# A change to a kernel

A Trainium2 kernel in Tile. Each change is traced through the code before it is run; then its result is given, and at the end why.

## The inputs

From the reference program:

~~~python
kernel_name = 'mk_cond_resid_d1_seqx_r4_1c5ae6'
~~~

The reference program's inputs, by name, type and shape:

~~~text
x: float32 [128, 64, 256]
cond_1024: float32 [128, 256]
L0_cond_w_q: float32 [256, 256]
L0_cond_b_q: float32 [256]
L0_cond_w_k: float32 [256, 256]
L0_cond_b_k: float32 [256]
L0_cond_w_v: float32 [256, 256]
L0_cond_b_v: float32 [256]
L0_cond_w_o: float32 [256, 256]
L0_cond_b_o: float32 [256]
L0_cond_w_f1: float32 [256, 1024]
L0_cond_b_f1: float32 [1024]
L0_cond_w_f2: float32 [1024, 256]
L0_cond_b_f2: float32 [256]
L0_cond_w_ada: float32 [256, 1536]
L0_cond_b_ada: float32 [1536]
~~~

## The kernel

This version passes the check below. Parts that the changes do not touch are left out, as marked.

~~~python
import collections
import heapq
import math
from contextlib import ExitStack
import concourse.bass as bass
import concourse.tile as tile
from concourse import mybir
from concourse.masks import make_identity
from concourse._compat import with_exitstack
F32 = mybir.dt.float32
AF = mybir.ActivationFunctionType
ALU = mybir.AluOpType
AX = mybir.AxisListType
MAXT = 0.9999899864196777
A = math.atanh(MAXT)
# ... lines 16 to 18 left out
SCL = 2.0**-16
RSCL = 2.0**-8
# ... lines 21 to 31 left out
        self.ap, self.tag, self.bufs, self.space = ap, tag, bufs, space
        self.psum = space == "psum"
# ... lines 34 to 38 left out
class Plan:
# ... lines 40 to 42 left out
        self.key = 0
        self.hold = {}
        self.span_, self.share = 2.6, 0.65
        self.filler, self.fill, self.fill_tag = None, (0.0, 0.0), (None, 0)
        self.open = None
    def tile(self, pool, shape, tag, name, bufs, dtype=F32, space="sbuf"):
        ap = pool.tile(shape, dtype, tag=tag, name=name, bufs=bufs)
        b = Buf(ap, tag, bufs, space)
        self.byname[ap.tensor.name] = b
        t = self.tags.setdefault(tag, [])
        b.seq = len(t)
        t.append(b)
        return ap
# ... lines 56 to 68 left out
    def add(self, ways, ins, outs, reserve=(), nbytes=0):
# ... lines 70 to 79 left out
        op.ways, op.eng, op.key, op.nbytes = ways, ways[0][0], (self.key, len(self.ops)), nbytes
        op.deps, op.bufs, op.n, op.fn = set(), [], len(self.ops), None
        seen = set()
        for ap, write in [(a, False) for a in ins] + [(a, True) for a in outs]:
# ... lines 84 to 105 left out
    def group(self, eng, reserve=()):
        plan = self
        class G:
            def __enter__(self):
                plan.open = [eng, [], 0.0, [], [], 0.0]
            def __exit__(self, *a):
                e, fns, occ, ins, outs, lat = plan.open
                plan.open = None
                plan.add([(e, lambda: [f() for f in fns], occ, lat, False)], ins, outs, reserve)
        return G()
    def run(self):
# ... lines 117 to 146 left out
        now, done, dma = 0.0, 0, 0.0
        recent = collections.deque()
        order = []
        def room(o):
# ... lines 151 to 159 left out
        while done < len(ops):
            progress = False
            for e in engines:
# ... lines 163 to 188 left out
                if pick is None:
                    tag, bufs = self.fill_tag
# ... lines 191 to 235 left out
                if o.nbytes:
                    dma = max(dma, now + 2.2) + o.nbytes / 250e3
# ... lines 238 to 259 left out
            while events and events[0][0] <= now + 1e-9:
                _, _, kind, o = heapq.heappop(events)
# ... lines 262 to 288 left out
    def _dve(self, fn, n, rate, ins, lock, more=0.0):
        return ("DVE", fn, 0.068 + n / rate + more, 0.115, lock and not self._ps(*ins))
    def _pool(self, fn, occ):
        return ("POOL", fn, occ, 0.11, True)
    def _act_way(self, fn, n, more=0.0):
        return ("ACT", fn, 0.095 + n / 1240.0 + more, 0.13, False)
    def ts(self, out, in0, s1, s2=None, op0=ALU.mult, op1=None, eng="DVE"):
        n = self._n(out)
        ptr = [s for s in (s1, s2) if not isinstance(s, (int, float, type(None)))]
        kw = {} if op1 is None else {"op1": op1}
        ways = []
        for e in eng.split("/"):
            if e == "DVE":
                rate = 960.0 if self._ps(in0, out) else 1330.0
                fn = lambda: self.nc.vector.tensor_scalar(out, in0, s1, s2, op0, **kw)
                ways.append(self._dve(fn, n, rate, [in0, out], True, 0.025 * len(ptr) * (n > 64)))
            elif e == "POOL":
                if op1 is None:
                    fn = lambda: self.nc.gpsimd.tensor_scalar(out, in0, s1, 1.0, op0, ALU.mult)
                else:
                    fn = lambda: self.nc.gpsimd.tensor_scalar(out, in0, s1, s2, op0, op1)
                ways.append(self._pool(fn, 0.16 + n / 700.0))
            else:
                assert op0 == ALU.mult and op1 in (None, ALU.add)
                if op1 is None:
                    fn2 = lambda: self.nc.scalar.activation(out, in0, AF.Copy, scale=s1)
                else:
                    fn2 = lambda: self.nc.scalar.activation(out, in0, AF.Identity, scale=s1, bias=s2)
                ways.append(self._act_way(fn2, n, 0.08 * len(ptr)))
        self.add(ways, [in0] + ptr, [out])
    def tt(self, out, a, b, op, eng="DVE"):
        n = self._n(out)
        ways = []
        for e in eng.split("/"):
            if e == "DVE":
                fn = lambda: self.nc.vector.tensor_tensor(out, a, b, op)
                ways.append(self._dve(fn, n, 960.0, [a, b], True))
            else:
                fn2 = lambda: self.nc.gpsimd.tensor_tensor(out, a, b, op)
                ways.append(self._pool(fn2, 0.1 + n / 465.0))
        self.add(ways, [a, b], [out])
    def stt(self, out, a, s, b, op0, op1, accum=None):
        n = self._n(out)
        ptr = [] if isinstance(s, (int, float)) else [s]
        fn = lambda: self.nc.vector.scalar_tensor_tensor(
            out, a, s, b, op0, op1, **({} if accum is None else {"accum_out": accum})
        )
        more = 0.05 * len(ptr) * (n > 64) + (0.0 if accum is None else 0.07)
        self.add(
            [self._dve(fn, n, 960.0, [a, b], True, more)], [a, b] + ptr, [out] + ([] if accum is None else [accum])
        )
# ... lines 340 to 342 left out
    def reduce(self, out, a):
        fn = lambda: self.nc.vector.tensor_reduce(out, a, AX.X, ALU.add)
        self.add([self._dve(fn, self._n(a), 960.0, [a], False)], [a], [out])
    def copy(self, out, a, eng="DVE"):
        n = self._n(out)
        ways = []
        for e in eng.split("/"):
            if e == "DVE":
                rate = 960.0 if self._ps(a) else 1330.0
                ways.append(self._dve(lambda: self.nc.vector.tensor_copy(out, a), n, rate, [a], True))
            else:
                ways.append(self._act_way(lambda: self.nc.scalar.activation(out, a, AF.Copy), n))
        self.add(ways, [a], [out])
    def bn(self, out, a):
        self.add([self._dve(lambda: self.nc.vector.bn_stats(out, a), self._n(a), 960.0, [a], False)], [a], [out])
    def act(self, out, a, func, scale=1.0, bias=None, accum=None):
        n = self._n(out)
        ptr = [s for s in (scale, bias) if s is not None and not isinstance(s, (int, float))]
        kw = {}
        if bias is not None:
            kw["bias"] = bias
        if accum is not None:
            kw["accum_out"] = accum
        fn = lambda: self.nc.scalar.activation(out, a, func, scale=scale, **kw)
        more = 0.05 * len(ptr) + (0.11 if accum is not None else 0.0)
# ... lines 368 to 374 stand in the diff
        self.add([("PE", lambda: self.nc.tensor.transpose(out, a, ident), 0.112, 0.2, False)], [a, ident], [out])
    def dmas(self, pairs, nbytes):
        fn = lambda: [self.nc.sync.dma_start(out=o, in_=i) for o, i in pairs]
        self.add([("SP", fn, 0.5 * len(pairs), 0.0, False)], [i for _, i in pairs], [o for o, _ in pairs], nbytes=nbytes)
    def dma(self, out, in_, nbytes, after=None):
        fn = lambda: self.nc.sync.dma_start(out=out, in_=in_)
        self.add([("SP", fn, 0.5, 0.0, False)], [in_], [out], nbytes=nbytes)
        if after is not None:
            self.ops[-1].deps.add(after)
        return self.ops[-1]
@with_exitstack
def kernel_body(
    ctx: ExitStack,
# ... lines 388 to 397 left out
    b_o: bass.AP,
    w_f1: bass.AP,
    b_f1: bass.AP,
    w_f2: bass.AP,
    b_f2: bass.AP,
    w_ada: bass.AP,
    b_ada: bass.AP,
    out: bass.AP,
):
    nc = tc.nc
    P = 128
    B, S, D = x.shape
    H = 16
    HD = D // H
# ... lines 412 to 421 stand in the diff
    sm = ctx.enter_context(tc.tile_pool(name="sm", bufs=2))
    dr = ctx.enter_context(tc.tile_pool(name="dr", bufs=1, space=bass.MemoryType.DRAM))
    ps = ctx.enter_context(tc.tile_pool(name="ps", bufs=4, space=bass.MemoryType.PSUM))
    pl = Plan(nc, tc)
    def T(shape, tag, name, bufs=2):
        return pl.tile(wk, shape, tag, name, bufs)
    def C(shape, name):
        return pl.tile(const, shape, name, name, 1)
# ... lines 430 to 438 stand in the diff
    ones = C([P, 1], "ones")
    nc.vector.memset(ones, 1.0)
    onesP = C([P, P], "onesP")
    nc.vector.memset(onesP, 1.0)
# ... lines 443 to 485 stand in the diff
        sm_, df, sv = sc("sm"), sc("df"), sc("sv")
        pl.tt(sm_, st[:, :, 1], st[:, :, 4], ALU.add)
        pl.tt(df, st[:, :, 1], st[:, :, 4], ALU.subtract)
        pl.tt(sv, st[:, :, 2], st[:, :, 5], ALU.add)
        s2 = sc("s2")
        pl.tt(s2, sm_, sm_, ALU.mult)
        pl.tt(df, df, df, ALU.mult)
        pl.stt(sv, df, D / 4.0, sv, ALU.mult, ALU.add)
        pl.stt(vv, s2, D / 4.0, sv, ALU.mult, ALU.add)
        m, rn = sc("m"), sc("rn")
        pl.ts(m, vv, EPS2, SCL, ALU.max, ALU.mult)
        rsqrt_core(rn, m, tag + "rn", room)
        nn, l1, l2, c, mm_, z = sc("nn"), sc("l1"), sc("l2"), sc("c"), sc("mm"), sc("z")
        pl.stt(nn, m, RSCL / SCL, rn, ALU.mult, ALU.mult)
        pl.ts(mm_, m, 1.0 / SCL, SMALL * SMALL, ALU.mult, ALU.min)
        pl.ts(nn, nn, MAXT, None, ALU.min)
        pl.ts(z, mm_, 1.0 / 11, None, ALU.mult)
        pl.act(l1, nn, AF.Ln, scale=1.0, bias=ones)
        pl.act(l2, nn, AF.Ln, scale=-1.0, bias=ones)
        for k in range(4, 0, -1):
            pl.stt(z, z, 1.0 / (2 * k + 1), mm_, ALU.add, ALU.mult)
        pl.tt(l1, l1, l2, ALU.subtract)
        pl.stt(l1, l1, 0.5 * RSCL, rn, ALU.mult, ALU.mult)
        pl.stt(z, z, 1.0, l1, ALU.add, ALU.subtract)
        pl.stt(z, nn, SMALL, z, ALU.is_lt, ALU.mult)
        pl.tt(c, z, l1, ALU.add)
        q, rq = sc("q"), sc("rq")
        pl.tt(q, c, c, ALU.mult)
        pl.stt(q, q, 1.0 / D, sv, ALU.mult, ALU.mult)
        pl.ts(q, q, LN_EPS, None, ALU.add)
# ... lines 516 to 526 stand in the diff
        pl.tt(m, m, p2, ALU.mult)
        pl.ts(m, m, TANH_M, None, ALU.min)
        a_, b_ = TANH_A, TANH_B
        k, d = sc("k"), sc("d")
        pl.stt(k, m, a_[1] / a_[0], m, ALU.add, ALU.mult)
        pl.stt(d, m, b_[1] / b_[0], m, ALU.add, ALU.mult)
        for c in a_[2:6]:
            pl.stt(k, k, c / a_[0], m, ALU.add, ALU.mult)
        pl.stt(d, d, b_[2] / b_[0], m, ALU.add, ALU.mult)
        pl.ts(d, d, b_[3] / b_[0], b_[0] / a_[0], ALU.add, ALU.mult)
        rd = sc("rd")
        pl.recip(rd, d)
        pl.stt(k, k, a_[6] / a_[0], rd, ALU.add, ALU.mult)
        pl.tt(k, k, f, ALU.mult)
        pl.stt(k, r[:, 1, :], RSCL, k, ALU.mult, ALU.min)
        y2, xy = sc("y2"), sc("xy")
        pl.tt(y2, k, k, ALU.mult)
        pl.tt(y2, y2, p2, ALU.mult)
        pl.tt(xy, k, xpd, ALU.mult)
        t1, den = sc("t1"), sc("den")
        pl.stt(t1, xy, 2.0, y2, ALU.mult, ALU.add)
        pl.tt(den, x2, y2, ALU.mult)
        pl.stt(den, xy, 2.0, den, ALU.mult, ALU.add)
        pl.ts(den, den, 1.0, EPS, ALU.add, ALU.max)
        rq = sc("rq")
        pl.recip(rq, den)
        a, b = sc("a", 2), sc("b", 2)
        pl.stt(a, t1, 1.0, rq, ALU.add, ALU.mult)
        pl.stt(b, x2, 1.0, k, ALU.subtract, ALU.mult)
        pl.stt(b, b, -1.0, rq, ALU.mult, ALU.mult)
        return a, b
# ... lines 558 to 568 stand in the diff
    pl.dma(bada[0], b_ada[0:512].partition_broadcast(P), 256 * KB)
# ... lines 570 to 576 stand in the diff
    cols = [slice(k * D, (k + 1) * D) for k in range(3)]
    pl.dmas([(wqkv[:, :, c], w.rearrange("(c p) f -> p c f", p=P)) for c, w in zip(cols, (w_q, w_k, w_v))], 768 * KB)
    pl.dmas([(bqkv[:, c], b.partition_broadcast(P)) for c, b in zip(cols, (b_q, b_k, b_v))], 384 * KB)
    for c in range(2):
        behind.append(pl.dma(wada[1][c], w_ada[c * P : (c + 1) * P, 512 : 6 * D], 512 * KB))
    for n in (1, 2):
        behind.append(pl.dma(bada[n], b_ada[n * 512 : (n + 1) * 512].partition_broadcast(P), 256 * KB))
    condT = T([P, 2, B], "kT", "condT", 1)
    cps = bank("cps")
    with pl.group("PE"):
        for c in range(2):
            pl.tr(cps[:, c * B : (c + 1) * B], cond_sb[:, c * P : (c + 1) * P], ident)
    pl.copy(condT.rearrange("p c b -> p (c b)"), cps[:, : 2 * B])
    parts = {}
    for k0, nk in ((0, 2), (2, 1), (3, 2), (5, 1)):
        parts[k0] = pl.tile(dr, [B, nk * D], f"ada_d{k0}", f"ada_d{k0}", 1)
    for n in range(3):
        aps = bank(f"aps{n}")
        with pl.group("PE"):
            for c in range(2):
                w = wada[0][c] if n == 0 else wada[1][c][:, (n - 1) * 512 : n * 512]
                pl.mm(aps, condT[:, c, :], w, c == 0, c == 1)
        for h in range(2):
            k = 2 * n + h
            part = slice(h * D, (h + 1) * D)
            one = 1.0 if k in (1, 4) else 0.0
            pl.stt(ada[n][:, part], aps[:, part], one, bada[n][:, part], ALU.add, ALU.add)
            if k in (1, 2, 4, 5):
                k0 = k - 1 if k in (1, 4) else k
                lo = max(0, k0 - 2 * n) * D
                if k in (1, 2, 5):
                    wrote = pl.dma(parts[k0], ada[n][:, lo : (h + 1) * D], (k - k0 + 1) * 128 * KB)
                else:
                    pl.dma(parts[3][:, 0:D], ada[1][:, D : 2 * D], 128 * KB)
# ... lines 611 to 624 stand in the diff
            )
        for j in range(NJ // 2):
            tw = bank(f"tw{j}")
            with pl.group("PE"):
                for k in range(2):
                    for c in range(2):
                        jj = 2 * j + k
                        pl.tr(
                            tw[:, k * D + c * P : k * D + (c + 1) * P],
                            w1[2 * c + jj // 4][:, jj % 4 * P : (jj % 4 + 1) * P], ident,
                        )
            pl.copy(wt[j][:, :, D : 2 * D], tw.rearrange("p (k d) -> p k d", k=2), eng="ACT/DVE")
        b1r = [T([P, P], "jx", f"b1r{j}", 2) for j in range(NJ)]
        for c in range(3):
            wp_ = bank(f"wmp{c}")
            for j in range(NJ):
                r = wt[j // 2][:, j % 2, :]
                if c < 2:
                    pl.mm(wp_, r[:, D + c * P : D + (c + 1) * P], r, j == 0, j == NJ - 1)
                else:
                    pl.ts(b1r[j], onesP, b1[:, j : j + 1], None, ALU.mult)
                    pl.mm(wp_, b1r[j], r, j == 0, j == NJ - 1)
            if c < 2:
                pl.copy(wm[:, c, :], wp_, eng="ACT/DVE")
            else:
                pl.copy(bm[:, 0:D], wp_[:, 0:D], eng="ACT/DVE")
                pl.ts(bm[:, D : 2 * D], wp_[:, D : 2 * D], 2.0, None, ALU.mult, eng="ACT/DVE")
        b1sq, bbp = small([P, 1], "b1sq", 1), bank("bbp")
        pl.stt(small([P, NJ], "b1j", 1), b1, 1.0, b1, ALU.mult, ALU.mult, accum=b1sq)
        pl.mm(bbp[:, 0:1], onesP, b1sq, True, True)
        pl.copy(bb, bbp[:, 0:1])
    def rows(dst, i0, n, k0, nk):
        for a in range(2):
            part = parts[k0]
            src = bass.AP(part.tensor, part.offset + (2 * i0 + a) * nk * D, [[0, S], [2 * nk * D, n], [1, nk * D]])
            op = pl.dma(dst[a * S : (a + 1) * S], src, S * n * nk * D * 4)
            if i0 == 2 and a == 1 and rows.last is None:
                rows.last = op
# ... lines 663 to 686 stand in the diff
            for c in range(2):
                for t in range(4):
# ... lines 689 to 695 stand in the diff
            j1 = T([P, D], "ja", f"j1{tag}{t}", 1)
            pl.act(j1, w[:, t, :], AF.Square, accum=w2c[:, t : t + 1])
            j2 = T([P, D], "ja", f"j2{tag}{t}", 1)
# ... lines 699 to 736 stand in the diff
        tq5 = tq.rearrange("p (a t f s) -> p a t f s", a=2, t=2, f=2)
        with pl.group("PE", [kT, qx]):
            for a in range(2):
                for t in range(2):
                    for f in range(2):
                        c0 = a * 256 + f * P
                        pl.tr(tq5[:, a, t, f, :], u[:, t, c0 : c0 + P], ident)
        for e in range(2):
            pl.act(
                qx.rearrange("p t f e s -> p (t f) e s")[:, :, e, :],
                tq5[:, 0].rearrange("p t f s -> p (t f) s"), AF.Copy, scale=par[:, e : e + 1],
            )
        pl.copy(kT.rearrange("p t f s -> p (t f s)"), tq[:, 512:1024], eng="DVE/ACT")
        pt = T([P, 4, 2, 2, 2, S], "pt", f"pt{tag}", 1)
        sc = [dbl(f"sc{tag}{k}").rearrange("p (r t f n) -> p r t f n", r=2, t=2, f=2) for k in range(2)]
        with pl.group("PE", [pt]):
            for t in range(2):
                for f in range(2):
                    for b in range(2):
                        for rg in range(4):
                            rows_ = slice(32 * rg, 32 * rg + 32)
                            toks = slice(S * b, S * b + S)
                            pl.mm(sc[rg // 2][toks, rg % 2, t, f], kT[rows_, t, f, toks], qx[rows_, t, f, :, toks], True, True)
# ... lines 760 to 766 stand in the diff
        avh = av.rearrange("p (b x) -> p b x", b=2)[:, :, : 16 * (HD + 1)].rearrange("p b (t h e) -> p b t h e", t=2, h=8)
        with pl.group("PE", [z]):
            for t in range(2):
                for h in range(8):
                    rg, e = h // 2, h % 2
                    for f in range(2):
                        for b in range(2):
                            toks = slice(S * b, S * b + S)
                            f_ = f ^ b
                            pl.mm(
                                avh[S * f_ : S * f_ + S, b, t, h, :], pt[toks, rg, t, f_, e, :], ve[toks, t, 8 * f_ + h, :],
                                True, True,
                            )
        rd = small([P, 2, 2, 8, 1], "rd")
        for b in range(2):
            pl.recip(rd[:, b], avh[:, b, :, :, HD : HD + 1])
            pl.tt(z[:, :, b], avh[:, b, :, :, 0:HD], rd[:, b].to_broadcast([P, 2, 8, HD]), ALU.mult)
        zT = T([P, 2, 2, 2, S], "zT", f"zT{tag}", 1)
        tz = bank(f"tz{tag}").rearrange("p (x f s) -> p x f s", x=4, f=2)
        zf = z.rearrange("p t b h d -> p (t b) (h d)")
        with pl.group("PE", [zT]):
            for k in range(4):
                pl.tr(tz[:, k].rearrange("p f s -> p (f s)"), zf[:, k, :], ident)
        for f in range(2):
            pl.copy(zT[:, f].rearrange("p t b s -> p (t b) s"), tz[:, :, f, :], eng="ACT/DVE")
# ... lines 792 to 888 stand in the diff
            pl.bn(st[:, i - i0, :], tile_of(i))
        norm_scalars(st, "n1", i1 - i0, *(t[:, i0:i1] for t in (s_all, o_all, x2_all)), BATCH)
    def passing(i):
        if i % 2 == 0:
# ... lines 893 to 916 stand in the diff
_INS = ["x", "cond_1024"] + [
    "L0_cond_" + n
    for n in (
        "w_q b_q w_k b_k w_v b_v w_o b_o w_f1 b_f1 w_f2 b_f2 w_ada b_ada".split()
    )
]
def kernel(**inputs):
    import numpy as _np
    import concourse.bacc as _bacc
    import concourse.tile as _tile
    from concourse import mybir as _mybir
    from concourse.bass_utils import run_bass_kernel_spmd as _run
    nc = _bacc.Bacc("TRN2", target_bir_lowering=False, num_devices=1)
    arrays, args = {}, []
    for name in _INS:
        a = _np.ascontiguousarray(inputs[name])
        arrays[f"in_{name}_dram"] = a
        args.append(
            nc.dram_tensor(
                f"in_{name}_dram", a.shape, _mybir.dt.from_np(a.dtype), kind="ExternalInput"
            ).ap()
        )
    shape = tuple(inputs["x"].shape)
    args.append(nc.dram_tensor("out_0_dram", shape, _mybir.dt.float32, kind="ExternalOutput").ap())
# ... lines 941 to 944 left out
~~~

## The check

Each version is built for the chip and then run in the instruction-level simulator with its race detector on. The run must end, and the outputs must be finite and agree with the reference within bounds. A version can fail by a data race, a semaphore race, a deadlock, NaN or inf, wrong values, a read of memory that it has not written, or a refusal by the build. The simulator fills memory that was never written with NaN and refuses most reads of bytes that still belong to an earlier tile. Tile gives a tile its slot at its first write; tiles of one tag take their slots in the order in which the code first writes them, while other ready work may be reordered; a deadlock over slots is found when the kernel is built.

## Change 1, to the kernel above

~~~diff
--- before.py
+++ after.py
@@ -368,7 +368,12 @@
         self.add([self._act_way(fn, n, more)], [a] + ptr, [out] + ([] if accum is None else [accum]))
     def mm(self, out, lhsT, rhs, start, stop):
         n, k = self._n(rhs), lhsT.shape[0]
-        occ = 2 * max(n / 1200.0 + 0.002, 0.11) if k == 128 else 0.031 if k == 64 else 0.0356
+        if k == 128:
+            occ = 2 * max(n / 1200.0 + 0.002, 0.11)
+        elif k == 64:
+            occ = 0.031
+        else:
+            occ = 0.0356 if n < 256 else n / 800.0
         fn = lambda: self.nc.tensor.matmul(out, lhsT=lhsT, rhs=rhs, start=start, stop=stop)
         self.add([("PE", fn, occ, 0.2, False)], [lhsT, rhs], [out])
     def tr(self, out, a, ident):
@@ -412,10 +417,11 @@
     FF = w_f1.shape[1]
     NJ = FF // P
     NT = B * S // P
-    G = 4
-    NG = NT // G
+    G = 8
+    NQ = NT // 4
+    GROUPS = [[0]] + [[q, q + 1] for q in range(1, NQ - 1, 2)] + [[NQ - 1]]
     R = _beta(HD / 2, 0.5) / _beta(D / 2, 0.5)
-    assert S == 64 and D == 256 and NT % G == 0 and G % 4 == 0
+    assert S == 64 and D == 256 and NQ % 2 == 0
     assert math.sqrt(H) / R < 1.0
     const = ctx.enter_context(tc.tile_pool(name="const", bufs=1))
     wk = ctx.enter_context(tc.tile_pool(name="wk", bufs=2))
@@ -430,9 +436,9 @@
     def small(shape, tag, bufs=2):
         return pl.tile(sm, shape, tag, tag, bufs)
     def bank(name):
-        return pl.tile(ps, [P, 512], "bank", name, 4, space="psum")
+        return pl.tile(ps, [P, 512], "bank", name, 2, space="psum")
     def dbl(name):
-        return pl.tile(ps, [P, 1024], "dbl", name, 2, space="psum")
+        return pl.tile(ps, [P, 1024], "dbl", name, 3, space="psum")
     nc.scalar.preload_act_table_set("natural_log_exp_and_others")
     ident = C([P, P], "ident")
     make_identity(nc, ident)
@@ -443,43 +449,50 @@
     first = C([P, P], "first")
     nc.vector.memset(first, 0.0)
     nc.vector.memset(first[0:1, :], 1.0)
+    rfs = {}
+    for k in range(4):
+        rfs[k] = C([P, P], f"rf{k}")
+        nc.vector.memset(rfs[k], 0.0)
     par = C([P, 2], "par")
     nc.vector.tensor_reduce(
         par, ident.rearrange("p (g e s) -> p e g s", e=2, s=HD), AX.XY, ALU.add
     )
+    GC = A * RSCL
     ves = [C([P, 2, H, HD + 1], f"ve{k}") for k in range(2)]
     for v in ves:
-        nc.vector.memset(v, R)
+        nc.vector.memset(v, R / GC)
     x_t = x.rearrange("(i a) s d -> (a s) i d", a=2)
     out_t = out.rearrange("(i a) s d -> (a s) i d", a=2)
     KB = 1024
     xs = {}
-    def load_x(g):
-        t = T([P, G, D], "x", f"x{g}", 2)
-        for h in range(G // 4):
-            i0 = g * G + 4 * h
-            pl.dma(t[:, 4 * h : 4 * h + 4, :], x_t[:, i0 : i0 + 4, :], 512 * KB, rows.last if g else None)
-        xs[g] = t
+    def load_x(q):
+        xs[q] = T([P, 4, D], "x", f"x{q}", 4)
+        pl.dma(xs[q], x_t[:, 4 * q : 4 * q + 4, :], 512 * KB, rows.last if q else None)
     def rsqrt_core(o, ss, tag, room=0):
-        shape = list(ss.shape)
-        room = [P, max(shape[1], room)] if len(shape) == 2 else shape
-        e = small(room, tag + "e", 2)[:, : shape[1]]
+        n = ss.shape[-1]
+        room = list(ss.shape[:-1]) + [max(n, room)]
+        e = small(room, tag + "e", 2)[..., :n]
         pl.act(e, ss, AF.Ln)
         pl.act(e, e, AF.Exp, scale=-0.5)
-        t = small(room, tag + "t", 2)[:, : shape[1]]
+        t = small(room, tag + "t", 2)[..., :n]
         pl.tt(t, e, ss, ALU.mult)
         pl.stt(t, t, -0.5, e, ALU.mult, ALU.mult)
         pl.stt(o, t, 1.5, e, ALU.add, ALU.mult)
-    def rsqrt_scaled(ss, tag):
-        shape = list(ss.shape)
-        m = small(shape, tag + "m", 2)
+    def rsqrt_scaled(ss, tag, room=0):
+        n = ss.shape[-1]
+        shape = list(ss.shape[:-1]) + [max(n, room)]
+        m = small(shape, tag + "m", 2)[..., :n]
         pl.ts(m, ss, EPS2, SCL, ALU.max, ALU.mult)
-        o = small(shape, tag + "o", 2)
-        rsqrt_core(o, m, tag)
+        o = small(shape, tag + "o", 2)[..., :n]
+        rsqrt_core(o, m, tag, room)
         return o
-    def clip_factor(o, ss, tag):
+    def clip_factor(o, ss, tag, inv=None):
         r = rsqrt_scaled(ss, tag)
         pl.ts(o, r, A * RSCL, 1.0, ALU.mult, ALU.min)
+        if inv is not None:
+            t = small(list(ss.shape), tag + "i")
+            pl.stt(t, ss, RSCL / A, r, ALU.mult, ALU.mult)
+            pl.ts(inv, t, 1.0, None, ALU.max)
     def norm_scalars(st, tag, n, s, o, vv, room=0):
         def sc(k, bufs=1):
             return small([P, max(n, room)], tag + k, bufs)[:, :n]
@@ -516,11 +529,12 @@
         rsqrt_core(rq, q, tag + "rq", room)
         pl.tt(s, c, rq, ALU.mult)
         pl.stt(o, sm_, -0.5, s, ALU.mult, ALU.mult)
-    def mobius_scalars(x2, wp, xpd, tag):
+    def mobius_scalars(x2, wp, xpd, tag, n):
         def sc(k, bufs=1):
-            return small([P, G], tag + k, bufs)
-        p2 = wp[:, 1, :]
-        r = rsqrt_scaled(wp, tag + "r")
+            return small([P, G], tag + k, bufs)[:, :n]
+        wp = wp[:, :, :n]
+        x2, xpd, p2 = x2[:, :n], xpd[:, :n], wp[:, 1, :]
+        r = rsqrt_scaled(wp, tag + "r", G)
         f, m = sc("f"), sc("m")
         pl.ts(f, r[:, 0, :], A * RSCL, 1.0, ALU.mult, ALU.min)
         pl.tt(m, f, f, ALU.mult)
@@ -558,11 +572,15 @@
     cond_sb = T([P, D], "z", "cond_sb", 1)
     pl.dma(cond_sb, cond, 128 * KB)
     wada, bada, ada, behind = [], [], [], []
-    for n, w in ((0, 512), (1, 1024)):
-        wada.append([T([P, w], "yTm" if n else "hT", f"wada{n}{c}", 2 if n else NJ + 1) for c in range(2)])
-    for n in range(3):
-        bada.append(T([P, 512], "hT", f"bada{n}", NJ + 1))
-        ada.append(T([P, 512], "hT", f"ada{n}", NJ + 1))
+    def pair_of(name, tag, bufs):
+        t = T([P, 2, 512], tag, name, bufs)
+        return [t[:, 0, :], t[:, 1, :]]
+    wada.append(pair_of("wada0", "x1", 6))
+    wada.append([T([P, 1024], "yTm", f"wada1{c}", 2) for c in range(2)])
+    bada += pair_of("bada0", "x1", 6)
+    (ada0, ada1), (bada_, ada_) = pair_of("ada0", "x1", 6), pair_of("bada2", "x1", 6)
+    bada.append(bada_)
+    ada += [ada0, ada1, ada_]
     for c in range(2):
         pl.dma(wada[0][c], w_ada[c * P : (c + 1) * P, 0:512], 256 * KB)
     load_x(0)
@@ -570,7 +588,7 @@
     wqkv = C([P, 2, 3 * D], "wqkv")
     bqkv = C([P, 3 * D], "bqkv")
     wo = C([P, 2, D], "wo")
-    bo = C([P, D], "bo")
+    bo = C([P, 2 * D], "bo")
     b1 = C([P, NJ], "b1")
     b2 = C([P, D], "b2")
     wm, bm, bb = C([P, 2, 2 * D], "wm"), C([P, 2 * D], "bm"), C([P, 1], "bb")
@@ -611,14 +629,15 @@
                     pl.dma(parts[3][:, D : 2 * D], ada[2][:, 0:D], 128 * KB)
     def load_rest():
         pl.dma(wo, w_o.rearrange("(c p) f -> p c f", p=P), 256 * KB, wrote)
-        pl.dma(bo, b_o.partition_broadcast(P), 128 * KB, wrote)
+        for t in range(2):
+            pl.dma(bo[:, t * D : (t + 1) * D], b_o.partition_broadcast(P), 128 * KB, wrote)
         pl.dma(b1, b_f1.rearrange("(j p) -> p j", p=P), 4 * KB, wrote)
         w1 = []
         for k in range(4):
-            w1.append(T([P, 512], "hT", f"w1_{k}", NJ + 1))
+            w1.append(T([P, 512], "f" if k < 2 else "gm", f"w1_{k}", 2))
             pl.dma(w1[k], w_f1[k // 2 * P : (k // 2 + 1) * P, k % 2 * 512 : (k % 2 + 1) * 512], 256 * KB, wrote)
         pl.dma(b2, b_f2.partition_broadcast(P), 128 * KB, wrote)
-        wt = [T([P, 2, 2 * D], "wt", f"wt{j}", NJ // 2) for j in range(NJ // 2)]
+        wt = [T([P, 2, 2 * D], "p2", f"wt{j}", 4) for j in range(NJ // 2)]
         for j in range(NJ // 2):
             pl.dma(
                 wt[j][:, :, 0:D], w_f2[2 * j * P : (2 * j + 2) * P].rearrange("(j p) f -> p j f", p=P), 256 * KB, wrote
@@ -663,24 +682,24 @@
                 for o in behind:
                     o.deps.add(op)
     rows.last = None
-    def modulated(src, l0, i0, s, o, k0, tag):
-        y = T([P, 4, D], "y" + tag[0], f"y{tag}", 1)
+    def modulated(src, i0, s, o, k0, tag):
+        y = T([P, 4, D], "y" + tag[0], f"y{tag}", 2)
         nss = small([P, 4], "nss" + tag[0])
         for t in range(4):
-            pl.ts(y[:, t, :], src[:, l0 + t, :], s[:, t : t + 1], o[:, t : t + 1], ALU.mult, ALU.add, eng="ACT/DVE")
+            pl.ts(y[:, t, :], src[:, t, :], s[:, t : t + 1], o[:, t : t + 1], ALU.mult, ALU.add, eng="ACT/DVE")
         for h in range(2):
             hs_ = slice(2 * h, 2 * h + 2)
             md = T([P, 2, 2 * D], "md" + tag[0], f"md{tag}{h}", 2)
             rows(md, i0 + 2 * h, 2, k0, 2)
             pl.tt(y[:, hs_, :], y[:, hs_, :], md[:, :, D : 2 * D], ALU.mult)
-            pl.tt(y[:, hs_, :], y[:, hs_, :], md[:, :, 0:D], ALU.add, eng="DVE/POOL" if i0 < G else "POOL")
+            pl.tt(y[:, hs_, :], y[:, hs_, :], md[:, :, 0:D], ALU.add, eng="DVE/POOL" if i0 < 4 else "POOL")
         for t in range(4):
             j = T([P, D], "ja", f"jy{tag}{t}", 1)
             pl.act(j, y[:, t, :], AF.Square, accum=nss[:, t : t + 1])
-        f = small([P, 4], "fy" + tag[0])
-        clip_factor(f, nss, "cf" + tag[0])
-        return y, f
-    def transposed(y, tag):
+        f, inv = small([P, 4], "fy" + tag[0]), small([P, 4], "fi" + tag[0])
+        clip_factor(f, nss, "cf" + tag[0], inv)
+        return y, f, inv
+    def transposed(y, inv, tag):
         yT = T([P, 2, 512], "yT" + tag[0], f"yT{tag}", 2)
         tp = dbl(f"tp{tag}")
         with pl.group("PE", [yT]):
@@ -689,7 +708,16 @@
                     pl.tr(tp[:, c * 512 + t * P : c * 512 + (t + 1) * P], y[:, t, c * P : (c + 1) * P], ident)
         for c in range(2):
             pl.copy(yT[:, c, :], tp[:, c * 512 : (c + 1) * 512], eng="ACT/DVE")
-        return yT
+        rf = rfs[(i_of(tag) // 4) % 2 + (2 if tag[0] == "m" else 0)]
+        pl.copy(rf.rearrange("p (t k) -> p t k", k=32)[:, :, 0], inv)
+        rT = T([P, P], "rT" + tag[0], f"rT{tag}", 2)
+        rp = bank(f"rp{tag}")
+        with pl.group("PE", [rT]):
+            pl.tr(rp[:, 0:P], rf, ident)
+        pl.copy(rT, rp[:, 0:P], eng="ACT/DVE")
+        return yT, rT
+    def i_of(tag):
+        return int(tag[1:])
     def gated(w, gt, p, x_row, w2c, p2c, xpc, tag):
         pl.tt(p, w, gt, ALU.mult)
         for t in range(2):
@@ -699,38 +727,57 @@
             pl.act(j2, p[:, t, :], AF.Square, accum=p2c[:, t : t + 1])
             j3 = T([P, D], "jd", f"j3{tag}{t}", 1)
             pl.stt(j3, x_row[:, t, :], 1.0, p[:, t, :], ALU.mult, ALU.mult, accum=xpc[:, t : t + 1])
-    def attention_pair(l, i0, t0, yT, fy, x_g, x1, wp, xpd):
+    def attention_pair(i0, t0, yT, rT, rq, x_q, x1, w2c, p2c, xpc):
         tag = f"a{i0}"
-        u = T([P, 2, 3 * D], "u", f"u{tag}", 2)
-        for t in range(2):
-            qk = dbl(f"qkv{tag}{t}")
-            cols = slice((t0 + t) * P, (t0 + t + 1) * P)
-            with pl.group("PE", [u]):
-                for n0, n1_ in ((0, 512), (512, 768)):
-                    for c in range(2):
-                        pl.mm(qk[:, n0:n1_], yT[:, c, cols], wqkv[:, c, n0:n1_], c == 0, c == 1)
-            pl.stt(u[:, t, :], qk[:, 0 : 3 * D], fy[:, t0 + t : t0 + t + 1], bqkv, ALU.mult, ALU.add)
-        hs = small([P, 6, H + 1], "hs")
-        for t in range(2):
-            usq = T([P, 3, D], "usq", f"usq{tag}{t}", 1)
-            pl.act(usq.rearrange("p a d -> p (a d)"), u[:, t, :], AF.Square)
-            pl.reduce(hs[:, 3 * t : 3 * t + 3, 0:H], usq.rearrange("p a (h e) -> p a h e", e=HD))
-        pl.reduce(hs[:, :, H : H + 1], hs[:, :, 0:H])
-        r = rsqrt_scaled(hs.rearrange("p a h -> p (a h)"), "rh").rearrange("p (a h) -> p a h", h=H + 1)
-        lim = small([P, 6, 1], "lim")
-        pl.ts(lim, r[:, :, H : H + 1], R * A * RSCL, R, ALU.mult, ALU.min)
-        g = small([P, 6, H], "g")
-        pl.stt(g, r[:, :, 0:H], A * RSCL, lim.to_broadcast([P, 6, H]), ALU.mult, ALU.min)
+        qk = dbl(f"qk{tag}").rearrange("p (t n) -> p t n", t=2)
+        vv = bank(f"vv{tag}").rearrange("p (t n) -> p t n", t=2)
+        u = T([P, 2, 512], "u", f"u{tag}", 2)
+        with pl.group("PE", [u]):
+            def bias(t, o_, n0, n1_, stop):
+                r_ = slice(32 * (t0 + t), 32 * (t0 + t) + 32)
+                pl.mm(o_[:, t], rT[r_, :], bqkv[r_, n0:n1_], False, stop)
+            for t in range(2):
+                cols = slice((t0 + t) * P, (t0 + t + 1) * P)
+                for c in range(2):
+                    pl.mm(qk[:, t], yT[:, c, cols], wqkv[:, c, 0:512], c == 0, False)
+                    pl.mm(vv[:, t], yT[:, c, cols], wqkv[:, c, 512:768], c == t == 0, False)
+                if t == 0:
+                    bias(0, vv, 512, 768, False)
+            bias(1, vv, 512, 768, True)
+            bias(0, qk, 0, 512, True)
+            bias(1, qk, 0, 512, True)
+        hs = small([P, 2, 3, H], "hs")
+        usq = T([P, 2, 512], "usq", f"usq{tag}", 1)
+        vsq = T([P, 2, D], "vsq", f"vsq{tag}", 1)
+        pl.act(usq, qk, AF.Square)
+        pl.act(vsq, vv, AF.Square)
+        pl.reduce(hs[:, :, 0:2, :].rearrange("p t a h -> p t (a h)"), usq.rearrange("p t (h e) -> p t h e", e=HD))
+        pl.reduce(hs[:, :, 2, :], vsq.rearrange("p t (h e) -> p t h e", e=HD))
+        hf, lim = small([P, 2, 3], "hf"), small([P, 2, 3], "lim")
+        pl.reduce(hf.rearrange("p t a -> p (t a)"), hs.rearrange("p t a h -> p (t a) h"))
+        pl.stt(lim, hf, 1.0 / R**2, rq[:, t0 : t0 + 2].unsqueeze(2).to_broadcast([P, 2, 3]), ALU.mult, ALU.max)
+        hsf = hs.rearrange("p t a h -> p (t a) h")
+        pl.stt(
+            hsf, hsf, 1.0, lim.rearrange("p t a -> p (t a)").unsqueeze(2).to_broadcast([P, 6, H]), ALU.mult, ALU.max
+        )
+        hs1 = hs.rearrange("p t a h -> p (t a h)")
+        e, g = small([P, 6 * H], "rhe"), small([P, 6 * H], "g")
+        pl.act(e, hs1, AF.Ln, scale=SCL)
+        pl.act(e, e, AF.Exp, scale=-0.5)
+        pl.stt(hs1, hs1, SCL, e, ALU.mult, ALU.mult)
+        pl.stt(hs1, hs1, -0.5, e, ALU.mult, ALU.mult)
+        pl.stt(g, hs1, 1.5, e, ALU.add, ALU.mult)
+        g4 = g.rearrange("p (t a h) -> p t a h", t=2, a=3)
         ve = ves[(i0 // 2) % 2]
         for t in range(2):
-            uq = u[:, t, 0:512].rearrange("p (a e) -> p a e", e=HD)
-            gq = g[:, 3 * t : 3 * t + 2, :].rearrange("p a h -> p (a h)")
-            pl.tt(uq, uq, gq.unsqueeze(2).to_broadcast([P, 2 * H, HD]), ALU.mult, eng="POOL")
-        for t in range(2):
             pl.tt(
-                ve[:, t, :, 0:HD], u[:, t, 512:768].rearrange("p (h e) -> p h e", e=HD),
-                g[:, 3 * t + 2, :].unsqueeze(2).to_broadcast([P, H, HD]), ALU.mult,
+                u[:, t].rearrange("p (h e) -> p h e", e=HD), qk[:, t].rearrange("p (h e) -> p h e", e=HD),
+                g4[:, t, 0:2].rearrange("p a h -> p (a h)").unsqueeze(2).to_broadcast([P, 2 * H, HD]), ALU.mult,
             )
+        pl.tt(
+            ve[:, :, :, 0:HD], vv.rearrange("p t (h e) -> p t h e", e=HD),
+            g4[:, :, 2].unsqueeze(3).to_broadcast([P, 2, H, HD]), ALU.mult,
+        )
         kT = T([P, 2, 2, P], "kT", f"kT{tag}", 1)
         qx = T([P, 2, 2, 2, P], "qx", f"qx{tag}", 1)
         tq = dbl(f"tq{tag}")
@@ -760,7 +807,7 @@
         for k in range(2):
             pl.act(
                 pt[:, 2 * k : 2 * k + 2].rearrange("p r t f e s -> p (r t f e s)"),
-                sc[k].rearrange("p r t f n -> p (r t f n)"), AF.Exp, scale=1.0 / math.sqrt(HD),
+                sc[k].rearrange("p r t f n -> p (r t f n)"), AF.Exp, scale=GC * GC / math.sqrt(HD),
             )
         z = T([P, 2, 2, 8, HD], "z", f"z{tag}", 1)
         av = dbl(f"av{tag}")
@@ -792,97 +839,114 @@
         zTf = zT.rearrange("p c t b s -> p c (t b s)")
         gt = T([P, 2, D], "ga", f"ga{tag}", 2)
         rows(gt, i0, 2, 2, 1)
-        wps = bank(f"wp{tag}")
+        wps = WPS(f"wp{tag}")
         with pl.group("PE"):
             for t in range(2):
                 for c in range(2):
-                    pl.mm(wps[:, t * D : (t + 1) * D], zTf[:, c, t * P : (t + 1) * P], wo[:, c, :], c == 0, False)
-                pl.mm(wps[:, t * D : (t + 1) * D], first, bo, False, True)
-        gated(
-            wps.rearrange("p (t d) -> p t d", t=2), gt, x1[:, l : l + 2, :], x_g[:, l : l + 2, :], wp[:, 0, l : l + 2], wp[:, 1, l : l + 2],
-            xpd[:, l : l + 2], tag,
-        )
-    def attention(g):
-        x_g = xs[g]
-        s, o, x2 = (t[:, g * G : (g + 1) * G] for t in (s_all, o_all, x2_all))
-        x1 = T([P, G, D], "x1", f"x1_{g}", 3)
+                    pl.mm(wps[:, t], zTf[:, c, t * P : (t + 1) * P], wo[:, c, :], c == t == 0, False)
+            pl.mm(wps.rearrange("p t d -> p (t d)"), first, bo, False, True)
+        gated(wps, gt, x1[:, t0 : t0 + 2, :], x_q[:, t0 : t0 + 2, :], w2c, p2c, xpc, tag)
+    def WPS(name):
+        return bank(name).rearrange("p (t d) -> p t d", t=2)
+    def attention(quads):
+        n = 4 * len(quads)
         wp, xpd = small([P, 2, G], "wpa"), small([P, G], "xpa")
-        for qd in range(G // 4):
-            i0 = g * G + 4 * qd
+        x1s = []
+        for k, qd in enumerate(quads):
+            pl.key = qd
+            i0 = 4 * qd
             tag = f"a{i0}"
-            y, fy = modulated(x_g, 4 * qd, i0, s[:, 4 * qd : 4 * qd + 4], o[:, 4 * qd : 4 * qd + 4], 0, tag)
-            yT = transposed(y, tag)
+            x_q = xs[qd]
+            x1 = T([P, 4, D], "x1", f"x1_{qd}", 6)
+            x1s.append(x1)
+            y, fy, inv = modulated(x_q, i0, s_all[:, i0 : i0 + 4], o_all[:, i0 : i0 + 4], 0, tag)
+            yT, rT = transposed(y, inv, tag)
+            rq = small([P, 4], "rq")
+            pl.stt(rq, inv, (A / R) ** 2, inv, ALU.mult, ALU.mult)
             for pr in range(2):
-                attention_pair(4 * qd + 2 * pr, i0 + 2 * pr, 2 * pr, yT, fy, x_g, x1, wp, xpd)
-        a, b = mobius_scalars(x2, wp, xpd, "ma")
-        for i in range(G):
-            ax = T([P, D], "jx", f"ax{g}_{i}", 2)
-            pl.ts(ax, x_g[:, i, :], a[:, i : i + 1], None, ALU.mult, eng="ACT/POOL")
-            pl.stt(x1[:, i, :], x1[:, i, :], b[:, i : i + 1], ax, ALU.mult, ALU.add)
-        return x1
-    def mlp(g, x1):
-        st = small([P, G, 6], "n2st")
-        for i in range(G):
-            pl.bn(st[:, i, :], x1[:, i, :])
+                c = slice(4 * k + 2 * pr, 4 * k + 2 * pr + 2)
+                attention_pair(i0 + 2 * pr, 2 * pr, yT, rT, rq, x_q, x1, wp[:, 0, c], wp[:, 1, c], xpd[:, c])
+        a, b = mobius_scalars(x2_all[:, 4 * quads[0] :], wp, xpd, "ma", n)
+        for i in range(n):
+            x_q, x1 = xs[quads[i // 4]], x1s[i // 4]
+            ax = T([P, D], "jx", f"ax{quads[0]}_{i}", 2)
+            pl.ts(ax, x_q[:, i % 4, :], a[:, i : i + 1], None, ALU.mult, eng="ACT/POOL")
+            pl.stt(x1[:, i % 4, :], x1[:, i % 4, :], b[:, i : i + 1], ax, ALU.mult, ALU.add)
+        return x1s
+    def mlp(quads, x1s):
+        n = 4 * len(quads)
+        key = pl.key
+        st = small([P, G, 6], "n2st")[:, :n, :]
+        for i in range(n):
+            pl.bn(st[:, i, :], x1s[i // 4][:, i % 4, :])
         s, o, x2 = small([P, G], "n2s"), small([P, G], "n2o"), small([P, G], "n2vv", 3)
-        norm_scalars(st, "n2", G, s, o, x2)
-        p2 = T([P, G, D], "p2", f"p2_{g}", 2)
+        norm_scalars(st, "n2", n, s[:, :n], o[:, :n], x2[:, :n], G)
         wp, xpd = small([P, 2, G], "wpm"), small([P, G], "xpm")
-        for qd in range(G // 4):
-            l0 = 4 * qd
-            i0 = g * G + l0
+        p2s = []
+        for kq, qd in enumerate(quads):
+            pl.key = key + kq * 0.5
+            i0 = 4 * qd
             tag = f"m{i0}"
-            y, fy = modulated(x1, l0, i0, s[:, l0 : l0 + 4], o[:, l0 : l0 + 4], 3, tag)
-            for t in range(4):
-                pl.ts(y[:, t, :], y[:, t, :], fy[:, t : t + 1], None, ALU.mult, eng="ACT/DVE")
-            yT = transposed(y, tag)
+            x1 = x1s[kq]
+            lq = slice(4 * kq, 4 * kq + 4)
+            y, fy, inv = modulated(x1, i0, s[:, lq], o[:, lq], 3, tag)
+            yT, rT = transposed(y, inv, tag)
+            p2 = T([P, 4, D], "p2", f"p2_{qd}", 4)
+            p2s.append(p2)
             nh, hw = small([P, 4], "nh"), []
             for m in (1, 0):
-                for k in range(2):
-                    hp = bank(f"h{'wm'[m]}{tag}{k}")
-                    if not m:
-                        hw.append(hp)
-                    with pl.group("PE"):
-                        for t in range(2 * k, 2 * k + 2):
-                            o_ = hp[:, t % 2 * D : (t % 2 + 1) * D]
+                hp = dbl(f"h{'wm'[m]}{tag}")
+                o_ = [hp[:, t * D : (t + 1) * D] for t in range(4)]
+                with pl.group("PE"):
+                    for t0 in range(2):
+                        for t in (t0, t0 + 2):
                             for c in range(2):
-                                pl.mm(o_, yT[:, c, t * P : (t + 1) * P], wm[:, c, m * D : (m + 1) * D], c == 0, False)
-                            pl.mm(o_, first, bm[:, m * D : (m + 1) * D], False, True)
+                                pl.mm(o_[t], yT[:, c, t * P : (t + 1) * P], wm[:, c, m * D : (m + 1) * D], c == t0 == 0, False)
+                        for t in (t0, t0 + 2):
+                            r_ = slice(32 * t, 32 * t + 32)
+                            pl.mm(o_[t], rT[r_, :], bm[r_, m * D : (m + 1) * D], False, t0 == 1)
+                for t in range(4):
                     if m:
-                        for t in range(2 * k, 2 * k + 2):
-                            j = T([P, D], "jd", f"jh{tag}{t}", 1)
-                            pl.stt(j, hp[:, t % 2 * D : (t % 2 + 1) * D], 1.0, y[:, t, :], ALU.mult, ALU.mult, accum=nh[:, t : t + 1])
+                        j = T([P, D], "jd", f"jh{tag}{t}", 1)
+                        pl.stt(j, o_[t], 1.0, y[:, t, :], ALU.mult, ALU.mult, accum=nh[:, t : t + 1])
+                    else:
+                        hw.append(o_[t])
+            f2 = small([P, 4], "f2")
+            pl.tt(f2, fy, fy, ALU.mult)
+            pl.tt(nh, nh, f2, ALU.mult)
             pl.ts(nh, nh, bb, None, ALU.add)
             fh = small([P, 4], "fh")
             clip_factor(fh, nh, "ch")
+            pl.tt(fh, fh, fy, ALU.mult)
             for k in range(2):
                 f = T([P, 2, D], "f", f"f{tag}{k}", 2)
                 gt = T([P, 2, D], "gm", f"gm{tag}{k}", 2)
                 rows(gt, i0 + 2 * k, 2, 5, 1)
                 for t in range(2):
                     tt_ = 2 * k + t
-                    pl.stt(f[:, t, :], hw[k][:, t * D : (t + 1) * D], fh[:, tt_ : tt_ + 1], b2, ALU.mult, ALU.add)
-                l = l0 + 2 * k
+                    pl.stt(f[:, t, :], hw[tt_], fh[:, tt_ : tt_ + 1], b2, ALU.mult, ALU.add)
+                c = slice(4 * kq + 2 * k, 4 * kq + 2 * k + 2)
                 gated(
-                    f, gt, p2[:, l : l + 2, :], x1[:, l : l + 2, :], wp[:, 0, l : l + 2], wp[:, 1, l : l + 2],
-                    xpd[:, l : l + 2], f"{tag}{k}",
+                    f, gt, p2[:, 2 * k : 2 * k + 2, :], x1[:, 2 * k : 2 * k + 2, :], wp[:, 0, c], wp[:, 1, c],
+                    xpd[:, c], f"{tag}{k}",
                 )
-        a, b = mobius_scalars(x2, wp, xpd, "mm")
-        for i in range(G):
+        a, b = mobius_scalars(x2, wp, xpd, "mm", n)
+        for i in range(n):
+            x1, p2, t = x1s[i // 4], p2s[i // 4], i % 4
+            i0 = 4 * quads[i // 4]
             if i % 2 == 0:
-                xr = T([P, 2, D], "xr", f"xr{g}_{i}", 2)
-                pl.dma(xr, x_t[:, g * G + i : g * G + i + 2, :], 256 * KB, rows.last)
-            bx = T([P, D], "jx", f"bx{g}_{i}", 2)
-            pl.stt(bx, x1[:, i, :], a[:, i : i + 1], xr[:, i % 2, :], ALU.mult, ALU.add)
-            pl.stt(p2[:, i, :], p2[:, i, :], b[:, i : i + 1], bx, ALU.mult, ALU.add)
-            if i % 4 == 3:
-                i0 = g * G + i - 3
-                pl.dma(out_t[:, i0 : i0 + 4, :], p2[:, i - 3 : i + 1, :], 512 * KB)
+                xr = T([P, 2, D], "xr", f"xr{i0}_{t}", 2)
+                pl.dma(xr, x_t[:, i0 + t : i0 + t + 2, :], 256 * KB, rows.last)
+            bx = T([P, D], "jx", f"bx{i0}_{t}", 2)
+            pl.stt(bx, x1[:, t, :], a[:, i : i + 1], xr[:, i % 2, :], ALU.mult, ALU.add)
+            pl.stt(p2[:, t, :], p2[:, t, :], b[:, i : i + 1], bx, ALU.mult, ALU.add)
+            if t == 3:
+                pl.dma(out_t[:, i0 : i0 + 4, :], p2, 512 * KB)
     def warm():
-        wt = ps.tile([P, 512], F32, tag="bank", name="wt", bufs=4)
+        wt = ps.tile([P, 512], F32, tag="bank", name="wt", bufs=2)
         nc.tensor.matmul(wt[:, 0:P], lhsT=ident, rhs=ident, start=True, stop=True)
     s_all, o_all, x2_all = C([P, NT], "s_all"), C([P, NT], "o_all"), C([P, NT], "x2_all")
-    BATCH = 6 * G
+    BATCH = 24
     def statistics(i0, i1, tile_of):
         st = small([P, BATCH, 6], "n1st", 1)[:, : i1 - i0, :]
         for i in range(i0, i1):
@@ -893,24 +957,24 @@
             t = passing.t = T([P, 2, D], "xp", f"xp{i}", 2)
             pl.dma(t, x_t[:, i : i + 2, :], 256 * KB, rows.last)
         return passing.t[:, i % 2, :]
-    LAG = 3
-    MKEY = []
-    batches = {0: (1, 2), 1: (2, 5), 3: (5, 10), 8: (10, 16)}
-    for g in range(NG):
-        pl.key = g
-        if g == 0:
-            statistics(0, G, lambda i: xs[0][:, i, :])
-            load_rest()
-        else:
-            load_x(g)
-        x1 = attention(g)
-        if g in batches:
-            pl.key = g + 0.5
-            statistics(batches[g][0] * G, batches[g][1] * G, passing)
-        pl.key = MKEY[g] if g < len(MKEY) else g + LAG
-        mlp(g, x1)
+    LAG = 3.5
+    batches = {0: (1, 3), 1: (3, 5), 3: (5, 10), 7: (10, 16)}
+    for quads in GROUPS:
+        for q in quads:
+            pl.key = q
+            if q == 0:
+                statistics(0, 4, lambda i: xs[0][:, i, :])
+                load_rest()
+            else:
+                load_x(q)
+        x1s = attention(quads)
+        if quads[0] in batches:
+            pl.key = quads[0] + 0.5
+            statistics(batches[quads[0]][0] * 4, batches[quads[0]][1] * 4, passing)
+        pl.key = quads[-1] + LAG
+        mlp(quads, x1s)
     pl.hold = {"PE": (0.3, 9999.0), "DVE": (0.2, 60.0)}
-    pl.filler, pl.fill, pl.fill_tag = warm, (8.0, 9999.0), ("bank", 4)
+    pl.filler, pl.fill, pl.fill_tag = warm, (8.0, 9999.0), ("bank", 2)
     pl.run()
     pl.issue()
     kernel_body.plan = pl
~~~

### Trace

1. The diff, hunk by hunk.
- `mm`: only the planner's cost figure `occ` changes.
- Header: `G = 8`, `NQ = NT // 4`, `GROUPS`.
- PSUM: tag "bank" goes to 2 buffers, tag "dbl" to 3.
- Constants: four `rf` tiles, `GC`, and `ves` filled with `R / GC`.
- `load_x` works per quad, with 4 buffers. The rsqrt helpers slice the last dimension, and `clip_factor` gains `inv`.
- `mobius_scalars` gains `n`. `wada0`, `bada` and `ada` move to tag "x1" (6), `bo` doubles, `w1` moves to "f"/"gm", `wt` to "p2" (4).
- `modulated` and `transposed` give `inv` and `rT`.
- `attention_pair` adds its bias on PE and scales straight from PSUM. The output projection uses one wide bias matmul.
- `attention`, `mlp` and the outer loop work on quad lists.

2. PSUM space. Two "bank" slots use 2 banks and three "dbl" slots use 6, which makes 8. `warm` allocates with `bufs=2` and `fill_tag` says 2, so the tag is consistent.

3. Loop cover. The last batch `(10, 16)` gives NQ = 16 and NT = 64. `GROUPS` is [0],[1,2],[3,4],...,[13,14],[15]. The batch keys 0, 1, 3, 7 are all group starts. Statistics for quads 1-2 come after group 0, 3-4 after [1,2], 5-9 after [3,4], and 10-15 after [7,8]. Group [9,10] reads quad 10, already in program order. The largest batch is 6 quads = 24 = `BATCH`. No quad lacks its scalars.

4. Does a start flag erase a live sum in `attention_pair`? `qk[:, 0]` and `qk[:, 1]` are 512 columns each, one bank each, with start at c = 0. `vv` is a single bank. Its start is `c == t == 0`, true only for t=0, c=0. The bits of columns 256-511 are cleared there, so `vv[:, 1]` at c=0 overwrites and at c=1 adds. The Trainium skill's PSUM page gives this as an allowed idiom for groups on disjoint columns. `bias(0, vv)` adds onto columns 0-255 with their bits set. In `mlp`, t=0 and t=2 start banks 0 and 1, and t=1, 3 never start. The projection does the same and ends with a 512-column add. All sums stand. On hardware, these regions without their own stop lose nothing, since the same page says last_mm has no effect there.

5. Do row tiles collide? The bias matmuls have K=32. In order: `bias(1, vv)` on rows 32-63 into the vv bank, `bias(0, qk)` on rows 0-31 into qk bank 0, `bias(1, qk)` on rows 32-63 into qk bank 1. For t0=2 the rows are 64-95 and 96-127. Neighbouring small tiles hit different banks. `bias(0, vv)` has K=128 matmuls between it and `bias(1, vv)`. In `mlp` the pairs (0,2) and (1,3) hit banks 0 and 1. A K=128 matmul directly before a K=32 one in the vv bank remains. It uses all row groups, and matmuls start and complete in program order. The page's measured collision is between row tiles of one tiling mode, which is not this case.

6. Is `rT` fully written, and right? `rf` is memset to 0, then `rf[..., 32t] = inv[:, t]`. The transpose puts inv of tile t in row 32t and zeros in the next 31. `bqkv` is broadcast over partitions, and every row of `bm` is equal because `b1r` has equal columns. So the matmul adds `inv * bias` only. The transpose fills all 128 columns of `rp[:, 0:P]`. Reuse of an `rf` two quads later is a tracked overlap on a named tile.

7. Scaling. `inv` = max(1, |y|/A): `ss * RSCL/A * r` with r = 256/|y|. The old factor on u, taken over to qk, is A·min(1/|h|, R/|T|, R·fy/A). The new code forms max(h², T²/R², inv²(A/R)²), then 256/sqrt of it, so multiplying by GC = A/256 gives the same. The scores carry `GC * GC`. The numerator from v lacks GC, and the ones column `R / GC` lacks it too, so they cancel. The Newton lines match `rsqrt_core` with SCL folded into Ln. In `mlp`, nh is multiplied by fy² and fh by fy, matching the removed scaling of y. Values agree.

8. Shapes. `hs` [P,2,3,16]: the first reduce writes [P,2,32] from [P,2,32,16], the second [P,2,16]. `hf` is written as [P,6]; `hf` and `lim` are both [P,2,3]. `u` holds 512 columns and `c0 + P` tops out at 512. The ve multiply has three free dims, as has the standing z multiply. Each DVE op has one PSUM input, and the POOL multiply of u is gone, so GpSimd never meets PSUM. For n=4, `wp[:, :, :n]` and the `[..., :n]` slices keep unwritten columns 4-7 out. How the builder takes an ellipsis is not shown.

9. Tag "x1": tiles wada0, bada0, ada0, bada2 take 4 of 6 slots, then x1_0 and x1_1. x1_2 needs one set-up tile freed, which set-up ends without needing any x1. `bada2` is loaded behind a `rows` DMA that needs only ada part 0, so there is no circle. The `wt` tiles fill all 4 p2 slots, and p2_0 comes after `wm`, which consumes them. `w1` in "f"/"gm" is likewise finished before the first MLP use.

10. "dbl" with three slots: only the score group takes two at once. Each of qk, tp, tq, av and the m=1 product drains through DVE/ACT without a further dbl; the m=0 product waits on nh from m=1, written first. "bank": vv, rp and wps each drain alone. No holder waits on a slot it blocks. The planner's choice is in left-out lines.

11. SBUF: added x 8, x1 12, p2 8, y 8, rT 2, usq/vsq 3, rf 2, bo 1 = 44 KiB. Removed hT 18, wt 16, u 4 = 38. Net about +6 KiB plus small tiles. Printed tags and constants come to about 190 KiB in all before, so about 196-201 of 208 after. Growth is small.

12. Weighing. No certain fault appears. The riskiest new access is the K=32 bias add into shared banks, closed by `c == t == 0` and by the interleaved order of the `bias` calls. Remaining risks are the left-out planner with fewer bank slots, and SBUF space. The forecast is that the version passes.

Verdict before the run: it passes the check (chance of passing: 79 in 100).

### Result

The version failed with a data race.

~~~text
PsumBankConflict: PSUM bank conflict (core 0): PE WRITE(vva0_194) and the earlier PE WRITE(vva0_194) both use PSUM bank 1, partitions 0-31, and nothing orders them: the earlier instruction is PE instruction #62 and engine PE is only synchronized with PE instructions through #57. PSUM collision: two Tensor Engine matmuls from different row tiles (stationary operands at SBUF partitions 0 and 32, tiling mode 32x128) write the same PSUM bank quadrant (partitions 0-127 and 0-127) without ordering. The PE array runs different row tiles of one tiling mode concurrently; on trn2 this is NRT error 1004 (PSUM_COLLISION) at 4 or more fp32 columns per matmul and silently wrong sums at 1-2 columns.
Prior Instruction I-3228 :  PE Matmult wait:S[DVE_49]>=67 out=[dt.float32@vva0_194_set:[[512, 128], [1, 256]]] in=[dt.float32@bqkv_105_set+512:[[768, 32], [1, 256]], dt.float32@rTa0_190_set:[[128, 32], [1, 128]]] start_tensor_calc=False stop_tensor_calc=False tile_size=(32, 128) tile_position=(0, 0) 
Current Instruction I-3233 :  PE Matmult out=[dt.float32@vva0_194_set+256:[[512, 128], [1, 256]]] in=[dt.float32@bqkv_105_set+25088:[[768, 32], [1, 256]], dt.float32@rTa0_190_set+4096:[[128, 32], [1, 128]]] start_tensor_calc=False stop_tensor_calc=True tile_size=(32, 128) tile_position=(32, 0) 
~~~

## Trying a fix

The message names two PE writes of `vva0_194` in bank 1: prior I-3228, bias for t=0, at row tile (0, 0), and current I-3233, bias for t=1, at (32, 0). The new `r_ = slice(32 * (t0 + t), ...)` gives each token tile its own row tile, while `vv` puts two token tiles in one bank. Step 5 took the four K=128 matmuls between as order; the detector does not: PE is synchronized through #57, the earlier write is #62. `mlp` repeats the slip: t=0,1 share a bank at rows 0,32, and t=2,3 at rows 64,96. A repair must give both tiles of a bank one row tile. Laying the two tiles of each pair side by side in `rT` does so for both places and leaves PSUM tags alone.

~~~diff
--- before.py
+++ after.py
@@ -710,10 +710,13 @@
             pl.copy(yT[:, c, :], tp[:, c * 512 : (c + 1) * 512], eng="ACT/DVE")
         rf = rfs[(i_of(tag) // 4) % 2 + (2 if tag[0] == "m" else 0)]
-        pl.copy(rf.rearrange("p (t k) -> p t k", k=32)[:, :, 0], inv)
-        rT = T([P, P], "rT" + tag[0], f"rT{tag}", 2)
+        pl.copy(
+            rf.rearrange("p (e q k) -> p q e k", e=2, k=32)[:, :, :, 0], inv.rearrange("p (q e) -> p q e", e=2)
+        )
+        rT = T([P, 2 * P], "rT" + tag[0], f"rT{tag}", 2)
         rp = bank(f"rp{tag}")
         with pl.group("PE", [rT]):
-            pl.tr(rp[:, 0:P], rf, ident)
-        pl.copy(rT, rp[:, 0:P], eng="ACT/DVE")
+            for e in range(2):
+                pl.tr(rp[0:64, e * P : (e + 1) * P], rf[:, e * 64 : (e + 1) * 64], ident)
+        pl.copy(rT[0:64, :], rp[0:64, 0 : 2 * P], eng="ACT/DVE")
         return yT, rT
     def i_of(tag):
@@ -735,6 +738,6 @@
         with pl.group("PE", [u]):
             def bias(t, o_, n0, n1_, stop):
-                r_ = slice(32 * (t0 + t), 32 * (t0 + t) + 32)
-                pl.mm(o_[:, t], rT[r_, :], bqkv[r_, n0:n1_], False, stop)
+                r_ = slice(16 * t0, 16 * t0 + 32)
+                pl.mm(o_[:, t], rT[r_, t * P : (t + 1) * P], bqkv[r_, n0:n1_], False, stop)
             for t in range(2):
                 cols = slice((t0 + t) * P, (t0 + t + 1) * P)
@@ -904,6 +907,6 @@
                                 pl.mm(o_[t], yT[:, c, t * P : (t + 1) * P], wm[:, c, m * D : (m + 1) * D], c == t0 == 0, False)
                         for t in (t0, t0 + 2):
-                            r_ = slice(32 * t, 32 * t + 32)
-                            pl.mm(o_[t], rT[r_, :], bm[r_, m * D : (m + 1) * D], False, t0 == 1)
+                            r_ = slice(16 * (t - t0), 16 * (t - t0) + 32)
+                            pl.mm(o_[t], rT[r_, t0 * P : (t0 + 1) * P], bm[r_, m * D : (m + 1) * D], False, t0 == 1)
                 for t in range(4):
                     if m:
~~~

Token tiles 0 and 1 now use rows 0-31, tiles 2 and 3 rows 32-63, so every shared bank sees one bias row tile. Column block t%2 of `rT` holds that tile's `inv` in the first row of its group, with zeros below, so values stay. New risks are two transposes with 64 output rows and 2 KiB more per partition over four `rT` buffers. Space, or a fault hidden behind the first, could still fail it; a pass is likelier. Chance of passing: 76 in 100.

The patched version passed the check.

The pass shows that one bias row tile per shared bank raises no conflict, in `attention_pair`, whose bank the message names, and in `mlp`, whose conflict was read from the code alone; no hunk was tested alone, and the patched version was not run on a chip. It cures the fault without added waits. The "must" of the try is too strong: a bank for each row tile, or a K=128 bias matmul as with `first`, would also keep two row tiles out of one bank, and a wait between the two writes would order them. Given up are the separate row tiles of `bias(0, qk)` and `bias(1, qk)`, which hit different banks and might have overlapped. SBUF space sufficed.

## Why change 1 failed

The deciding rule is in the message and on the Trainium skill's PSUM page: different row tiles may not write one bank at once, and software must order them. Disjoint columns do not help. Before the change DVE added `bqkv`, and `bo` and `bm` were added through `first` with K=128. The score matmuls (K=32) and the `avh` matmuls (K=64) gave each row tile a bank of its own, so in the printed code no bank took two row tiles.

Harm on a chip is unclear. Both writes are of one tiling mode, as in the page's measured collision. But here four full-array matmuls stand between, and the TensorE page says matmuls complete in program order.

The trace in hindsight. Step 5 reached the exact pair and dismissed it because K=128 matmuls stand between the two calls. Its program-order statement and its "which is not this case" speak of a K=128 matmul before a K=32 one; the two bias writes do share one tiling mode. The PSUM page makes row tiles the exception and leaves their ordering to software; nothing in the printed code waits between the two calls.

Its claim that the `mlp` pairs (0,2) and (1,3) "hit banks 0 and 1" is true within each pair, but it never set the two pairs side by side.

The code gave a pattern: the standing score matmuls index `sc[rg // 2][toks, rg % 2, t, f]`, so each of the four row groups has its own bank. The patched version takes the other way, one row group for both tiles of a bank.

Step 4 is right about the bits, but that idiom settles accumulation only. Step 11 shows no sum for its "about 190 KiB in all before"; its 44 and 38 KiB recount correctly with NJ = 8. Step 12 inherited the error of step 5: it called the K=32 adds closed by `c == t == 0` and the order of the `bias` calls, and neither orders two row tiles.

To carry over. When a change adds matmuls with K below 128, list for each PSUM bank the start partitions of the stationary operands over the life of the tile in it. Two different row tiles of one tiling mode that write the same bank and 32-partition quadrant need a real wait or an explicit drain between them; otherwise give them separate banks or use one row tile. Neither disjoint columns nor full-array matmuls in between satisfied this check.
